# A change to a kernel

A Trainium2 kernel in raw Bass. Each change is traced through the code before it is run; then its result is given, and at the end why.

## The inputs

From the reference program:

~~~python
kernel_name = 'mk_conv_preact_d2_conv_nhwc768_c8d5a5'
~~~

The reference program's inputs, by name, type and shape:

~~~text
x: float32 [4, 32, 32, 768]
L0_conv_Wq: float32 [768, 768]
L0_conv_bq: float32 [768]
L0_conv_Wk: float32 [768, 768]
L0_conv_bk: float32 [768]
L0_conv_Wv: float32 [768, 768]
L0_conv_bv: float32 [768]
L0_conv_Wp: float32 [768, 768]
L0_conv_bp: float32 [768]
L0_conv_rel_h: float32 [63, 64]
L0_conv_rel_w: float32 [63, 64]
L1_conv_qkv_w: float32 [2304, 768]
L1_conv_out_w: float32 [768, 768]
~~~

## The kernel

This version passes the check below. Parts that the changes do not touch are left out, as marked.

~~~python
import concourse.bass as bass
from concourse import mybir
F32 = mybir.dt.float32
F32R = mybir.dt.float32r
ALU = mybir.AluOpType
ACT = mybir.ActivationFunctionType
AX = mybir.AxisListType
IMAGES, SIDE, CHANNELS, HEADS, LAYERS = 4, 32, 768, 12, 2
TOKENS = SIDE * SIDE
HEAD_DIM = CHANNELS // HEADS
CT = CHANNELS // 128
QT = TOKENS // 128
HALF = TOKENS // 2
CHUNK = 256
QK_CHUNKS, V_CHUNKS, O_CHUNKS = 6, 3, 3
CHUNKS = QK_CHUNKS + V_CHUNKS + O_CHUNKS
QK_TILES = 2 * CT
REL = 2 * SIDE - 1
GROUP = CHANNELS // 32
GROUP_SPAN = 3
EPS = 1e-5
REACH, RADIUS = 7, 3
P_SLOTS = 4
ORDER = [[0, 1, 2, 3, 4, 5, 6, 7], [0, 7, 1, 6, 2, 5, 3, 4]]
def centre(i):
    return min(max(i, RADIUS), SIDE - 1 - RADIUS)
def query_span(layer, key_tile):
    if layer == 0:
        return 0, TOKENS
    rows = range(4 * key_tile, 4 * key_tile + 4)
    near = [i for i in range(SIDE) if any(abs(centre(i) - r) <= RADIUS for r in rows)]
    return near[0] * SIDE, (near[-1] + 1) * SIDE
def key_span(query_tile):
    c = [centre(i) for i in range(4 * query_tile, 4 * query_tile + 4)]
    return (min(c) - RADIUS) * SIDE, (max(c) + RADIUS + 1) * SIDE
def group_blocks():
    return [(i, j) for j in range(GROUP_SPAN) for i in range(GROUP_SPAN) if abs(i - j) <= 1]
class Memory:
    def __init__(self, nc, at):
        self.nc, self.at = nc, at
    def put(self, name, shape, dtype=F32):
        size = 4
        for n in shape[1:]:
            size *= n
        t = self.nc.alloc_sbuf_tensor_at(name, shape, dtype, offset=self.at)
        self.at += (size + 31) // 32 * 32
        return t
def build(nc, x_in, w_in, bqk_in, scale_in, bv_in, bp_in, rel_in, onehot_in, mask_in, group_in,
# ... lines 49 to 54 left out
    k_hi = [m.put(f"k_hi{s}", [128, TOKENS], F32R) for s in range(2)]
    k_lo = [m.put(f"k_lo{s}", [128, TOKENS], F32R) for s in range(2)]
    q_max = [m.put(f"q_max{s}", [128, TOKENS], F32R) for s in range(2)]
# ... lines 58 to 68 left out
    mean_var = m.put("mean_var", [128, CT, 2])
    group_mv = m.put("group_mv", [128, CT, 2])
    shift2 = m.put("shift2", [128, 2, CT])
    variance = m.put("variance", [128, CT])
    power = m.put("power", [128, CT])
    rstd = m.put("rstd", [128, CT])
    max_part = m.put("max_part", [128, QT, 2])
    shared = m.at
    q_hi = [m.put(f"q_hi{s}", [128, TOKENS], F32R) for s in range(2)]
    q_lo = [m.put(f"q_lo{s}", [128, TOKENS], F32R) for s in range(2)]
    end = m.at
    m.at = shared
    w_hi1 = m.put("w_hi1", [128, CT, CHUNK], F32R)
# ... lines 82 to 89 left out
    m.at = shared
    prob = m.put("prob", [128, P_SLOTS, TOKENS])
    acc = [m.put(f"acc{s}", [128, TOKENS]) for s in range(2)]
    v_head = [m.put(f"v_head{s}", [128, QT, HEAD_DIM]) for s in range(2)]
    q_rel = m.put("q_rel", [128, TOKENS])
    max_cols = m.put("max_cols", [128, 64 + QT * 128], F32R)
    recip = m.put("recip", [128, HALF])
    stage = m.put("stage", [128, TOKENS])
    score = nc.alloc_psum_tensor("score", [128, 2, 2, HALF], F32)
    small = nc.alloc_psum_tensor("small", [128, 2, HALF], F32)
    head_out = nc.alloc_psum_tensor("head_out", [128, 2, HALF], F32)
    small_all = small[:, :, :].rearrange("p a b -> p (a b)")
    def sem(name):
        return nc.alloc_semaphore(name)
# ... lines 104 to 108 left out
    a_hi_ok, a_lo_ok, w_hi_ok, w_lo_ok = (sem(n) for n in ("a_hi_ok", "a_lo_ok", "w_hi_ok", "w_lo_ok"))
    qk_mm, qk_ok, v_mm, v_ok, o_mm, o_ok = (sem(n) for n in (
        "qk_mm", "qk_ok", "v_mm", "v_ok", "o_mm", "o_ok"))
    mask_ok, cols_zero, o_hi_ok, o_lo_ok = (sem(n) for n in ("mask_ok", "cols_zero", "o_hi_ok", "o_lo_ok"))
    q_rel_ok, v_head_ok, q_hi_ok, k_hi_ok, q_max_ok, q_lo_ok, k_lo_ok = (sem(n) for n in (
        "q_rel_ok", "v_head_ok", "q_hi_ok", "k_hi_ok", "q_max_ok", "q_lo_ok", "k_lo_ok"))
    pos_mm, pos_hi_ok, pos_lo_ok = sem("pos_mm"), sem("pos_hi_ok"), sem("pos_lo_ok")
    max_mm, max_part_ok, max_cols_ok, max_row_mm, max_row_ok = (sem(n) for n in (
        "max_mm", "max_part_ok", "max_cols_ok", "max_row_mm", "max_row_ok"))
    score_ok, prob_ok, pv_done, added, sum_mm, recip_ok, head_done = (sem(n) for n in (
        "score_ok", "prob_ok", "pv_done", "added", "sum_mm", "recip_ok", "head_done"))
    acc_zero, recip_used = sem("acc_zero"), sem("recip_used")
    passed = {e.engine: sem(f"passed_{n}") for n, e in (
        ("tensor", nc.tensor), ("vector", nc.vector), ("gpsimd", nc.gpsimd), ("sync", nc.sync))}
    START = {id(prob_ok): 2, id(pv_done): P_SLOTS, id(added): P_SLOTS, id(head_done): 2,
             id(sum_mm): 2, id(qk_ok): 4, id(o_mm): 5, id(w_hi_ok): 1, id(w_lo_ok): 1}
    def start(s):
        return START.get(id(s), 0)
    def head_rows(s):
        return slice(64 * s, 64 * s + 64)
    def pos_rows(s):
        return slice(64 - 64 * s, 128 - 64 * s)
    def max_row(s):
        return 64 - 64 * s
    class At:
        def __init__(self, image, layer, pair=None, slot=None):
            self.image, self.layer, self.pair, self.slot = image, layer, pair, slot
        def phases(self, per, extra):
            return self.image * (2 * per) + (self.layer * per + extra)
        def layer0(self, per, extra):
            return self.image * per + extra
        def heads(self, per, extra):
            return self.image * (2 * HEADS * per) + self.pair * (2 * per) + (
                (self.layer * HEADS + self.slot) * per + extra)
        def heads2(self, per0, per1, extra):
            per = per1 if self.layer else per0
            return self.image * (HEADS * (per0 + per1)) + self.pair * (2 * per) + (
                self.layer * HEADS * per0 + self.slot * per + extra)
        def heads0(self, per, extra):
            return self.image * (HEADS * per) + self.pair * (2 * per) + (self.slot * per + extra)
    def each_head(engine, image, layer, prepare, main):
        prepare(At(image, layer, 0, 0))
        main(At(image, layer, 0, 0), At(image, layer, 0, 1), True)
        with engine.Fori(0, HEADS // 2 - 1) as j:
            main(At(image, layer, j, 1), At(image, layer, j + 1, 0), False)
            main(At(image, layer, j + 1, 0), At(image, layer, j + 1, 1), False)
        main(At(image, layer, HEADS // 2 - 1, 1), None, False)
    N_SETUP = 11
    def wait_apart(engine, semaphore, count):
        engine.wait_ge(semaphore, count)
        engine.sem_inc(passed[engine.engine], 1)
    def wait_multiplied(engine, at, c):
        if c < QK_CHUNKS and c >= 0:
            engine.wait_ge(qk_mm, at.phases(4 * QK_CHUNKS, 4 * (c + 1)))
        elif c >= QK_CHUNKS and c < QK_CHUNKS + V_CHUNKS:
            engine.wait_ge(v_mm, at.phases(V_CHUNKS * QT, QT * (c - QK_CHUNKS + 1)))
        else:
            engine.wait_ge(o_mm, at.phases(2 * CT, 4 * (c % CHUNKS - (CHUNKS - O_CHUNKS) + 1)
                                           - (2 * CT if c < 0 else 0)) + start(o_mm))
    def max_steps(layer, t):
        return {4: [0, 1], 5: [2, 3], 6: [4, 5], 7: [6, 7]}.get(t, [])
    MAX_PER = [2 * QT, QT]
    with nc.Block() as block:
        @block.sync
        def _(sp):
            for dst, src in ((group, group_in), (rel, rel_in), (bqk, bqk_in), (scale, scale_in),
                             (bv, bv_in), (bp, bp_in)):
                sp.dma_start(dst[:], src).then_inc(const_in, 16)
            sp.dma_start(qk[:, 0, 0:128], ident_in).then_inc(const_in, 16)
            sp.dma_start(qk[:, 1, :], onehot_in).then_inc(const_in, 16)
            with sp.Fori(0, IMAGES) as image:
                wait_apart(sp, y_sent, image * (16 * CT) + 16)
                sp.dma_start(x[:, :, :], x_in[image]).then_inc(x_in_sem, 16)
                for layer in range(LAYERS):
                    at = At(image, layer)
                    for c in range(CHUNKS):
                        if c == QK_CHUNKS + V_CHUNKS:
                            wait_apart(sp, score_ok, at.phases(HEADS * QT, HEADS * QT))
                        sp.wait_ge(w_hi_ok, at.phases(CHUNKS, c) + start(w_hi_ok))
                        sp.wait_ge(w_lo_ok, at.phases(CHUNKS, c) + start(w_lo_ok))
                        sp.dma_start(raw[:, :, :].rearrange("p a b -> p (a b)"),
                                     w_in[layer, c]).then_inc(raw_in, 16)
                        if c == QK_CHUNKS + V_CHUNKS - 1 and layer == 1:
                            sp.wait_ge(v_ok, at.phases(V_CHUNKS * QT, V_CHUNKS * QT))
                            sp.dma_start(stage[:, :], mask_in).then_inc(stage_in, 16)
                for o in range(CT):
                    wait_apart(sp, o_ok, At(image, 1).phases(2 * CT, 2 * o + 2))
                    sp.dma_start(y_out[image, :, o, :], x[:, o, :]).then_inc(y_sent, 16)
            sp.wait_ge(y_sent, 16 * CT * IMAGES + 16)
        @block.gpsimd
        def _(gp):
            for s, n in ((prob_ok, 2), (pv_done, P_SLOTS), (added, P_SLOTS), (head_done, 2),
                         (sum_mm, 2), (qk_ok, 4), (o_mm, 5), (w_hi_ok, 1), (w_lo_ok, 1),
                         (y_sent, 16)):
                gp.sem_inc(s, n)
            with gp.Fori(0, IMAGES) as image:
                for layer in range(LAYERS):
                    at = At(image, layer)
                    gp.wait_ge(var_ok, at.phases(1, 1))
                    nc.gpsimd.tensor_tensor(rstd[:, :], variance[:, :], power[:, :],
                                            ALU.pow).then_inc(rstd_ok, 1)
                    wait_apart(gp, v_ok, at.phases(V_CHUNKS * QT, V_CHUNKS * QT))
                    nc.gpsimd.memset(max_cols[:, :].bitcast(F32), 0.0).then_inc(cols_zero, 1)
                    def prepare(h):
                        nc.gpsimd.tensor_copy(
                            v_head[h.slot][:, :, :],
                            v[:, :, bass.ds(h.pair * 128 + h.slot * 64, HEAD_DIM)]).then_inc(v_head_ok, 1)
                    def main(h, nxt, first):
                        if nxt is not None:
                            wait_apart(gp, pv_done, h.heads(QT, 0) + start(pv_done))
                            prepare(nxt)
                        total = acc[h.slot]
                        wait_apart(gp, sum_mm, h.heads(1, -1) + start(sum_mm))
                        if layer == 1:
                            nc.gpsimd.memset(total[:, :], 0.0).then_inc(acc_zero, 1)
                            gp.wait_ge(acc_zero, image * HEADS + (h.pair * 2 + (h.slot + 1)))
                        for t in range(QT):
                            a, b = query_span(layer, ORDER[layer][t])
                            if layer == 0 and t == 0:
                                continue
                            gp.wait_ge(prob_ok, h.heads(QT, t + 1) + start(prob_ok))
                            if t > 1 or (layer == 1 and t > 0):
                                gp.wait_ge(added, h.heads(QT, t) + start(added))
                            before = prob[:, 0, :] if layer == 0 and t == 1 else total[:, a:b]
                            nc.gpsimd.tensor_tensor(
                                total[:, a:b], before, prob[:, t % P_SLOTS, 0:b - a],
                                ALU.add).then_inc(added, 2 if layer == 0 and t == 1 else 1)
                    each_head(gp, image, layer, prepare, main)
        @block.scalar
        def _(act):
            def weight_hi(at, c):
                act.wait_ge(raw_in, at.phases(16 * CHUNKS, 16 * (c + 1)))
                wait_multiplied(act, at, c - 2)
                nc.scalar.activation(w_hi[c % 2][:, :, :], raw[:, :, :], ACT.Copy).then_inc(w_hi_ok, 1)
            with act.Fori(0, IMAGES) as image:
                for layer in range(LAYERS):
# ... lines 245 to 265 left out
                    def prepare(h, step):
                        rows, where = head_rows(h.slot), pos_rows(h.slot)
                        if step == 0:
                            if layer == 0:
                                nc.scalar.activation(q_rel[rows, :], qk[rows, h.pair, :],
                                                     ACT.Copy).then_inc(q_rel_ok, 1)
                            nc.scalar.activation(q_hi[h.slot][rows, :], qk[rows, h.pair, :],
                                                 ACT.Copy).then_inc(q_hi_ok, 1)
                        elif step == 1:
                            nc.scalar.activation(k_hi[h.slot][rows, :], qk[rows, h.pair + CT, :],
                                                 ACT.Copy).then_inc(k_hi_ok, 1)
                        elif step == 2:
                            nc.scalar.activation(q_max[h.slot][rows, :], qk[rows, h.pair, :],
                                                 ACT.Copy).then_inc(q_max_ok, 1)
                        elif layer == 0:
                            act.wait_ge(pos_mm, h.heads0(1, 1))
                            a = where.start
                            nc.scalar.activation(q_hi[h.slot][a:a + SIDE, :], small_all[a:a + SIDE, :],
                                                 ACT.Copy).then_inc(pos_hi_ok, 1)
                            nc.scalar.activation(
                                q_hi[h.slot][a + SIDE:a + 2 * SIDE, :].rearrange("p (h w) -> p w h", w=SIDE),
                                small_all[a + SIDE:a + 2 * SIDE, :].rearrange("p (w h) -> p w h", h=SIDE),
                                ACT.Copy).then_inc(pos_hi_ok, 1)
                    def main(h, nxt, first):
                        for t in range(QT):
                            a, b = query_span(layer, ORDER[layer][t])
                            act.wait_ge(score_ok, h.heads(QT, t + 1))
                            act.wait_ge(pv_done, h.heads(QT, t + 1 - P_SLOTS) + start(pv_done))
                            act.wait_ge(added, h.heads(QT, t + 1 - P_SLOTS) + start(added))
                            nc.scalar.activation(
                                prob[:, t % P_SLOTS, 0:b - a],
                                score[:, t % 2, :, :].rearrange("p a b -> p (a b)")[:, 0:b - a],
                                ACT.Exp).then_inc(prob_ok, 1)
                            if nxt is not None and t < 4:
                                prepare(nxt, t)
                    def prepare_all(h):
                        act.wait_ge(w_lo_ok, at.phases(CHUNKS, QK_CHUNKS + V_CHUNKS) + start(w_lo_ok))
                        for step in range(4):
                            prepare(h, step)
                    each_head(act, image, layer, prepare_all, main)
                    for i in range(CT):
                        act.wait_ge(head_done, at.phases(HEADS, HEADS) + start(head_done))
                        if layer == 0:
                            nc.scalar.activation(a_hi[:, i, :], qk[:, i, :], ACT.Identity,
                                                 bias=bv[:, i:i + 1]).then_inc(o_hi_ok, 1)
                        else:
                            nc.scalar.activation(a_hi[:, i, :], qk[:, i, :], ACT.Copy).then_inc(o_hi_ok, 1)
                        if i in (0, 1):
                            weight_hi(at, QK_CHUNKS + V_CHUNKS + i)
                    weight_hi(at, CHUNKS - 1)
        @block.vector
        def _(dve):
            def weight_lo(at, c, more=0, s=None):
                dve.wait_ge(w_hi_ok, more + at.phases(CHUNKS, c + 1) + start(w_hi_ok))
                s = c % 2
                nc.vector.tensor_tensor(w_lo[s][:, :, :], raw[:, :, :], w_hi[s][:, :, :].bitcast(F32),
                                        ALU.subtract).then_inc(w_lo_ok, 1)
            nc.vector.memset(ones[:, :], 1.0).then_inc(const_ok, 1)
            nc.vector.memset(power[:, :], -0.5).then_inc(const_ok, 1)
# ... lines 325 to 336 left out
            with dve.Fori(0, IMAGES) as image:
                for layer in range(LAYERS):
# ... lines 339 to 399 left out
                    def prepare(h, part):
                        rows, where, s = head_rows(h.slot), pos_rows(h.slot), h.slot
                        if part == 0:
                            dve.wait_ge(q_hi_ok, h.heads(1, 1))
                            nc.vector.tensor_tensor(q_lo[s][rows, :], qk[rows, h.pair, :],
                                                    q_hi[s][rows, :].bitcast(F32),
                                                    ALU.subtract).then_inc(q_lo_ok, 1)
                            dve.wait_ge(k_hi_ok, h.heads(1, 1))
                            nc.vector.tensor_tensor(k_lo[s][rows, :], qk[rows, h.pair + CT, :],
                                                    k_hi[s][rows, :].bitcast(F32),
                                                    ALU.subtract).then_inc(k_lo_ok, 1)
                        if part == 1 and layer == 0:
                            a = where.start
                            dve.wait_ge(pos_hi_ok, h.heads0(2, 1))
                            nc.vector.tensor_tensor(q_lo[s][a:a + SIDE, :], small_all[a:a + SIDE, :],
                                                    q_hi[s][a:a + SIDE, :].bitcast(F32),
                                                    ALU.subtract).then_inc(pos_lo_ok, 1)
                            dve.wait_ge(pos_hi_ok, h.heads0(2, 2))
                            a += SIDE
                            nc.vector.tensor_tensor(
                                q_lo[s][a:a + SIDE, :].rearrange("p (h w) -> p w h", w=SIDE),
                                small_all[a:a + SIDE, :].rearrange("p (w h) -> p w h", h=SIDE),
                                q_hi[s][a:a + SIDE, :].rearrange("p (h w) -> p w h", w=SIDE).bitcast(F32),
                                ALU.subtract).then_inc(pos_lo_ok, 1)
                        if part == 2:
                            n = 0
                            for t in range(QT):
                                for half in range(2 if layer == 0 else 1):
                                    dve.wait_ge(max_mm, h.heads2(*MAX_PER, n + 1))
                                    size = HALF if layer == 0 else key_span(t)[1] - key_span(t)[0]
                                    nc.vector.reduce_max(max_part[:, t, half:half + 1],
                                                         small[:, n % 2, 0:size], AX.X)\
                                        .then_inc(max_part_ok, 1)
                                    n += 1
                            dve.wait_ge(max_part_ok, h.heads2(*MAX_PER, n))
                            dst = max_cols[:, 64:].rearrange("p (t c) -> p t c", c=128)[:, :, 0]
                            if layer == 0:
                                nc.vector.tensor_tensor(dst, max_part[:, :, 0], max_part[:, :, 1],
                                                        ALU.max).then_inc(max_cols_ok, 1)
                            else:
                                nc.vector.tensor_copy(dst, max_part[:, :, 0]).then_inc(max_cols_ok, 1)
                            dve.wait_ge(max_row_mm, h.heads(1, 1))
                            r = max_row(s)
                            nc.vector.tensor_copy(q_max[s][r:r + 1, :], small_all[r:r + 1, :])\
                                .then_inc(max_row_ok, 1)
                    def normalise(h):
                        dve.wait_ge(sum_mm, h.heads(1, 1) + start(sum_mm))
                        nc.vector.reciprocal(recip[:, :], small[:, 0, :]).then_inc(recip_ok, 1)
                        dve.wait_ge(recip_ok, h.heads(1, 1))
                        rows = head_rows(h.slot)
                        for half in range(2):
                            part = head_rows(half)
                            last = nc.vector.tensor_tensor(
                                qk[rows, h.pair, half * HALF:(half + 1) * HALF],
                                head_out[part, h.slot, :], recip[part, :], ALU.mult)
                            last.then_inc(*((head_done, 1) if half else (recip_used, 1)))
                    def prepare_all(h):
                        dve.wait_ge(cols_zero, at.phases(1, 1))
                        for part in range(3):
                            prepare(h, part)
                    def main(h, nxt, first):
                        if nxt is not None:
                            prepare(nxt, 0)
                        if not first:
                            before = At(image, layer, h.pair if h.slot else h.pair - 1, 1 - h.slot)
                            normalise(before)
                        if nxt is not None:
                            prepare(nxt, 1)
                            prepare(nxt, 2)
                        else:
                            normalise(h)
# ... lines 471 to 495 left out
        def _(pe):
            def split_product(out, w, a, first, last):
                nc.tensor.matmul(out, w[0], a[0], start=first, stop=False)
                nc.tensor.matmul(out, w[0], a[1], start=False, stop=False)
                return nc.tensor.matmul(out, w[1], a[0], start=False, stop=last)
            pe.wait_ge(const_ok, N_SETUP)
            with pe.Fori(0, IMAGES) as image:
                for layer in range(LAYERS):
                    at = At(image, layer)
                    pe.wait_ge(mv_ok, at.phases(CT, CT))
                    def averages(bank, stats, width, done):
                        for j in range(CT):
                            from_tiles = [(n, i + j // GROUP_SPAN * GROUP_SPAN)
                                          for n, (i, k) in enumerate(blocks) if k == j % GROUP_SPAN]
                            for k, (n, i) in enumerate(from_tiles):
                                last = nc.tensor.matmul(small[:, bank, j * width:(j + 1) * width],
                                                        group[:, n, :], stats(i), start=(k == 0),
                                                        stop=(k == len(from_tiles) - 1))
                        last.then_inc(done, 1)
# ... lines 515 to 532 left out
                    for c in range(V_CHUNKS):
                        chunk, s = QK_CHUNKS + c, c % 2
                        pe.wait_ge(w_lo_ok, at.phases(CHUNKS, chunk + 1) + start(w_lo_ok))
                        for t in range(QT):
                            n = c * QT + t
                            if n < 4:
                                pe.wait_ge(qk_ok, at.phases(4 * QK_CHUNKS, 4 * QK_CHUNKS - 3 + n) + start(qk_ok))
                            else:
                                pe.wait_ge(v_ok, at.phases(V_CHUNKS * QT, n - 3))
                            tok = slice(t * 128, (t + 1) * 128)
                            for i in range(CT):
                                last = split_product(score[:, n // 2 % 2, n % 2, 0:CHUNK],
                                                     (a_hi[:, i, tok], a_lo[:, i, tok]),
                                                     (w_hi[s][:, i, :], w_lo[s][:, i, :]),
                                                     i == 0, i == CT - 1)
                            last.then_inc(v_mm, 1)
                    def position(h):
                        rows, a = head_rows(h.slot), pos_rows(h.slot).start
                        wait_apart(pe, q_rel_ok, h.heads0(1, 1))
                        by_row = q_rel[rows, :].rearrange("p (h w) -> p h w", w=SIDE)
                        for i in range(SIDE):
                            window = slice(SIDE - 1 - i, 2 * SIDE - 1 - i)
                            nc.tensor.matmul(small_all[a:a + SIDE, i * SIDE:(i + 1) * SIDE],
                                             rel[rows, 0, window], by_row[:, i, :], start=True, stop=True)
                            last = nc.tensor.matmul(small_all[a + SIDE:a + 2 * SIDE, i * SIDE:(i + 1) * SIDE],
                                                    rel[rows, 1, window], by_row[:, :, i],
                                                    start=True, stop=True)
                        last.then_inc(pos_mm, 1)
                    def maximum(h, tiles):
                        s = h.slot
                        for t in tiles:
                            if t == 0:
                                pe.wait_ge(q_hi_ok, h.heads(1, 1))
                                pe.wait_ge(k_hi_ok, h.heads(1, 1))
                                if layer == 0:
                                    pe.wait_ge(pos_lo_ok, h.heads0(2, 2))
                            for half in range(2 if layer == 0 else 1):
                                n = 2 * t + half if layer == 0 else t
                                a, b = (half * HALF, (half + 1) * HALF) if layer == 0 else key_span(t)
                                if n >= 2:
                                    pe.wait_ge(max_part_ok, h.heads2(*MAX_PER, n - 1))
                                nc.tensor.matmul(small[:, n % 2, 0:b - a],
                                                 q_hi[s][:, t * 128:(t + 1) * 128], k_hi[s][:, a:b],
                                                 start=True, stop=True).then_inc(max_mm, 1)
                    def maximum_row(h):
                        pe.wait_ge(max_cols_ok, h.heads(1, 1))
                        for t in range(QT):
                            a = t * 128 + 64 * h.slot
                            last = nc.tensor.matmul(small_all[:, t * 128:(t + 1) * 128],
                                                    max_cols[:, a:a + 128], ident[:, :],
                                                    start=True, stop=True)
                        last.then_inc(max_row_mm, 1)
                    def scores(h, step):
                        s, t = h.slot, ORDER[layer][step]
                        a, b = query_span(layer, t)
                        pe.wait_ge(prob_ok, h.heads(QT, step - 1) + start(prob_ok))
                        keys = slice(t * 128, (t + 1) * 128)
                        pieces = [(a, a + HALF), (a + HALF, b)] if b - a > HALF else [(a, b)]
                        if step == 0:
                            pe.wait_ge(q_lo_ok, h.heads(1, 1))
                        for w, x_, first, stop in ((k_hi, q_hi, True, False), (k_hi, q_lo, False, False),
                                                   (k_lo, q_max, False, True)):
                            if step == 0 and stop:
                                pe.wait_ge(k_lo_ok, h.heads(1, 1))
                                pe.wait_ge(q_max_ok, h.heads(1, 1))
                                pe.wait_ge(max_row_ok, h.heads(1, 1))
                            for n, (p, q) in enumerate(pieces):
                                last = nc.tensor.matmul(score[:, step % 2, n, 0:q - p], w[s][:, keys],
                                                        x_[s][:, p:q], start=first, stop=stop)
                        last.then_inc(score_ok, 1)
                    def values(h, step):
                        s = h.slot
                        steps = [step] if layer == 0 else [step - 1, step]
                        if step == 0 or (layer == 1 and step == 1):
                            pe.wait_ge(v_head_ok, h.heads(1, 1))
                            pe.wait_ge(head_done, h.heads(1, -1) + start(head_done))
                        pe.wait_ge(prob_ok, h.heads(QT, step + 1) + start(prob_ok))
                        for u in steps:
                            t = ORDER[layer][u]
                            a, b = query_span(layer, t)
                            for half in range(2):
                                p, q = max(a, half * HALF), min(b, (half + 1) * HALF)
                                if p >= q:
                                    continue
                                first = (u == 0 or (layer == 1 and u == 1))
                                last_u = QT - 1 if layer == 0 else QT - 1
                                out = head_out[head_rows(half), s, p - half * HALF:q - half * HALF]
                                last = nc.tensor.matmul(out, v_head[s][:, t, :],
                                                        prob[:, u % P_SLOTS, p - a:q - a],
                                                        start=first, stop=(u == last_u),
                                                        skip_group_check=(layer == 1))
                        last.then_inc(pv_done, len(steps))
                    def sums(h):
                        pe.wait_ge(added, h.heads(QT, QT) + start(added))
                        for half in range(2):
                            last = nc.tensor.matmul(small[head_rows(half), 0, :], ones[:, :],
                                                    acc[h.slot][:, half * HALF:(half + 1) * HALF],
                                                    start=True, stop=True)
                        last.then_inc(sum_mm, 1)
                    def prepare(h):
                        pe.wait_ge(v_ok, at.phases(V_CHUNKS * QT, V_CHUNKS * QT))
                        if layer == 0:
                            position(h)
                        else:
                            pe.wait_ge(mask_ok, image * 4 + 4)
                        maximum(h, range(QT))
                        maximum_row(h)
                    def main(h, nxt, first):
                        before = None
                        if not first:
                            before = At(image, layer, h.pair if h.slot else h.pair - 1, 1 - h.slot)
                        for t in range(QT):
                            scores(h, t)
                            if layer == 0:
                                if t > 0:
                                    values(h, t - 1)
                                elif before is not None:
                                    values(before, QT - 1)
                            elif t % 2 == 0:
                                if t > 0:
                                    values(h, t - 1)
                                elif before is not None:
                                    values(before, QT - 1)
                            if t == 1 and before is not None:
                                sums(before)
                            if nxt is None:
                                continue
                            if t == 2 and layer == 0:
                                if before is not None:
                                    pe.wait_ge(head_done, before.heads(1, 1) + start(head_done))
                                pe.wait_ge(max_row_ok, h.heads(1, 1))
                                position(nxt)
                            if t == 4 and layer == 1 and before is not None:
                                pe.wait_ge(head_done, before.heads(1, 1) + start(head_done))
                            maximum(nxt, max_steps(layer, t))
                        if nxt is not None:
                            maximum_row(nxt)
                        else:
                            values(h, QT - 1)
                            pe.wait_ge(head_done, before.heads(1, 1) + start(head_done))
                            sums(h)
                    each_head(pe, image, layer, prepare, main)
                    for n in range(2 * CT):
                        o, half = n // 2, n % 2
                        chunk = QK_CHUNKS + V_CHUNKS + o // 2
                        s, cols = chunk % 2, slice(o % 2 * 128, o % 2 * 128 + 128)
                        if n % 4 == 0:
                            pe.wait_ge(w_lo_ok, at.phases(CHUNKS, chunk + 1) + start(w_lo_ok))
                        if n >= 4:
                            pe.wait_ge(o_ok, at.phases(2 * CT, n - 3))
                        h = slice(half * HALF, (half + 1) * HALF)
                        for c in range(CT):
                            if n == 0:
                                pe.wait_ge(o_lo_ok, at.phases(CT, c + 1))
                            last = split_product(score[:, n // 2 % 2, n % 2, :],
                                                 (w_hi[s][:, c, cols], w_lo[s][:, c, cols]),
                                                 (a_hi[:, c, h], a_lo[:, c, h]), c == 0, c == CT - 1)
                        last.then_inc(o_mm, 1)
def kernel(**inputs):
    import numpy as np
# ... lines 693 to 695 left out
    def tiles(a):
        a = np.asarray(a)
        return np.ascontiguousarray(a.reshape(CT, 128, -1).transpose(1, 0, 2))
    def vector_tiles(a):
        return np.ascontiguousarray(np.asarray(a).reshape(-1, 128).T)
    def chunks(w):
        w = tiles(w)
        return [w[:, :, n:n + CHUNK].reshape(128, CT * CHUNK) for n in range(0, w.shape[2], CHUNK)]
# ... lines 704 to 737 left out
    args = [nc.dram_tensor(k, a.shape, mybir.dt.from_np(a.dtype), kind="ExternalInput").ap()
            for k, a in arrays.items()]
    y = nc.dram_tensor("y_t", (IMAGES, 128, CT, TOKENS), F32, kind="ExternalOutput").ap()
# ... lines 741 to 745 left out
~~~

## The check

Each version is built for the chip and then run in the instruction-level simulator with its race detector on. The run must end, and the outputs must be finite and agree with the reference within bounds. A version can fail by a data race, a semaphore race, a deadlock, NaN or inf, wrong values, a read of memory that it has not written, or a refusal by the build. The simulator fills memory that was never written with NaN and refuses most reads of bytes that still belong to an earlier tile.

## Change 1, to the kernel above

~~~diff
--- before.py
+++ after.py
@@ -72,7 +72,7 @@
     variance = m.put("variance", [128, CT])
     power = m.put("power", [128, CT])
     rstd = m.put("rstd", [128, CT])
-    max_part = m.put("max_part", [128, QT, 2])
+    max_part = m.put("max_part", [128, 2 * QT])
     shared = m.at
     q_hi = [m.put(f"q_hi{s}", [128, TOKENS], F32R) for s in range(2)]
     q_lo = [m.put(f"q_lo{s}", [128, TOKENS], F32R) for s in range(2)]
@@ -93,6 +93,7 @@
     v_head = [m.put(f"v_head{s}", [128, QT, HEAD_DIM]) for s in range(2)]
     q_rel = m.put("q_rel", [128, TOKENS])
     max_cols = m.put("max_cols", [128, 64 + QT * 128], F32R)
+    sums = m.put("sums", [128, HALF])
     recip = m.put("recip", [128, HALF])
     stage = m.put("stage", [128, TOKENS])
     score = nc.alloc_psum_tensor("score", [128, 2, 2, HALF], F32)
@@ -115,13 +116,14 @@
     pos_mm, pos_hi_ok, pos_lo_ok = sem("pos_mm"), sem("pos_hi_ok"), sem("pos_lo_ok")
     max_mm, max_part_ok, max_cols_ok, max_row_mm, max_row_ok = (sem(n) for n in (
         "max_mm", "max_part_ok", "max_cols_ok", "max_row_mm", "max_row_ok"))
+    max_row2_ok, sums_out = sem("max_row2_ok"), sem("sums_out")
     score_ok, prob_ok, pv_done, added, sum_mm, recip_ok, head_done = (sem(n) for n in (
         "score_ok", "prob_ok", "pv_done", "added", "sum_mm", "recip_ok", "head_done"))
     acc_zero, recip_used = sem("acc_zero"), sem("recip_used")
     passed = {e.engine: sem(f"passed_{n}") for n, e in (
         ("tensor", nc.tensor), ("vector", nc.vector), ("gpsimd", nc.gpsimd), ("sync", nc.sync))}
     START = {id(prob_ok): 2, id(pv_done): P_SLOTS, id(added): P_SLOTS, id(head_done): 2,
-             id(sum_mm): 2, id(qk_ok): 4, id(o_mm): 5, id(w_hi_ok): 1, id(w_lo_ok): 1}
+             id(sum_mm): 2, id(recip_ok): 1, id(qk_ok): 4, id(o_mm): 5, id(w_hi_ok): 1, id(w_lo_ok): 1}
     def start(s):
         return START.get(id(s), 0)
     def head_rows(s):
@@ -165,8 +167,11 @@
         else:
             engine.wait_ge(o_mm, at.phases(2 * CT, 4 * (c % CHUNKS - (CHUNKS - O_CHUNKS) + 1)
                                            - (2 * CT if c < 0 else 0)) + start(o_mm))
-    def max_steps(layer, t):
-        return {4: [0, 1], 5: [2, 3], 6: [4, 5], 7: [6, 7]}.get(t, [])
+    MAX_IN_STEP = [[0, 0, 0, 2, 3, 3, 4, 4], [0, 0, 0, 1, 2, 1, 2, 2]]
+    MAX_AFTER = {0: [], 1: [2], 2: [0, 2], 3: [0, 1, 2], 4: [0, 1, 2, 2]}
+    def max_turn(layer, t, part):
+        n = sum(MAX_IN_STEP[layer][:t])
+        return [n + k for k, p in enumerate(MAX_AFTER[MAX_IN_STEP[layer][t]]) if p == part]
     MAX_PER = [2 * QT, QT]
     with nc.Block() as block:
         @block.sync
@@ -198,7 +203,7 @@
         @block.gpsimd
         def _(gp):
             for s, n in ((prob_ok, 2), (pv_done, P_SLOTS), (added, P_SLOTS), (head_done, 2),
-                         (sum_mm, 2), (qk_ok, 4), (o_mm, 5), (w_hi_ok, 1), (w_lo_ok, 1),
+                         (sum_mm, 2), (recip_ok, 1), (qk_ok, 4), (o_mm, 5), (w_hi_ok, 1), (w_lo_ok, 1),
                          (y_sent, 16)):
                 gp.sem_inc(s, n)
             with gp.Fori(0, IMAGES) as image:
@@ -286,8 +291,18 @@
                                 q_hi[h.slot][a + SIDE:a + 2 * SIDE, :].rearrange("p (h w) -> p w h", w=SIDE),
                                 small_all[a + SIDE:a + 2 * SIDE, :].rearrange("p (w h) -> p w h", h=SIDE),
                                 ACT.Copy).then_inc(pos_hi_ok, 1)
+                    def sums_copy(h):
+                        act.wait_ge(sum_mm, h.heads(1, 1) + start(sum_mm))
+                        act.wait_ge(recip_ok, h.heads(1, 0) + start(recip_ok))
+                        nc.scalar.activation(sums[:, :], small[:, 0, :], ACT.Copy).then_inc(sums_out, 1)
                     def main(h, nxt, first):
+                        r = max_row(h.slot)
+                        act.wait_ge(max_row_mm, h.heads(1, 1))
+                        nc.scalar.activation(q_max[h.slot][r:r + 1, HALF:], small[r:r + 1, 1, :],
+                                             ACT.Copy).then_inc(max_row2_ok, 1)
                         for t in range(QT):
+                            if nxt is not None and t == 3:
+                                prepare(nxt, 3)
                             a, b = query_span(layer, ORDER[layer][t])
                             act.wait_ge(score_ok, h.heads(QT, t + 1))
                             act.wait_ge(pv_done, h.heads(QT, t + 1 - P_SLOTS) + start(pv_done))
@@ -296,8 +311,12 @@
                                 prob[:, t % P_SLOTS, 0:b - a],
                                 score[:, t % 2, :, :].rearrange("p a b -> p (a b)")[:, 0:b - a],
                                 ACT.Exp).then_inc(prob_ok, 1)
-                            if nxt is not None and t < 4:
+                            if nxt is not None and t < 3:
                                 prepare(nxt, t)
+                            if not first and t == 1:
+                                sums_copy(At(image, layer, h.pair if h.slot else h.pair - 1, 1 - h.slot))
+                        if nxt is None:
+                            sums_copy(h)
                     def prepare_all(h):
                         act.wait_ge(w_lo_ok, at.phases(CHUNKS, QK_CHUNKS + V_CHUNKS) + start(w_lo_ok))
                         for step in range(4):
@@ -422,30 +441,24 @@
                                 q_hi[s][a:a + SIDE, :].rearrange("p (h w) -> p w h", w=SIDE).bitcast(F32),
                                 ALU.subtract).then_inc(pos_lo_ok, 1)
                         if part == 2:
-                            n = 0
-                            for t in range(QT):
-                                for half in range(2 if layer == 0 else 1):
-                                    dve.wait_ge(max_mm, h.heads2(*MAX_PER, n + 1))
-                                    size = HALF if layer == 0 else key_span(t)[1] - key_span(t)[0]
-                                    nc.vector.reduce_max(max_part[:, t, half:half + 1],
-                                                         small[:, n % 2, 0:size], AX.X)\
-                                        .then_inc(max_part_ok, 1)
-                                    n += 1
-                            dve.wait_ge(max_part_ok, h.heads2(*MAX_PER, n))
+                            for n in range(MAX_PER[layer]):
+                                t = n // 2 if layer == 0 else n
+                                size = HALF if layer == 0 else key_span(t)[1] - key_span(t)[0]
+                                dve.wait_ge(max_mm, h.heads2(*MAX_PER, n + 1))
+                                nc.vector.reduce_max(max_part[:, n:n + 1], small[:, n % 2, 0:size],
+                                                     AX.X).then_inc(max_part_ok, 1)
+                            dve.wait_ge(max_part_ok, h.heads2(*MAX_PER, MAX_PER[layer]))
                             dst = max_cols[:, 64:].rearrange("p (t c) -> p t c", c=128)[:, :, 0]
                             if layer == 0:
-                                nc.vector.tensor_tensor(dst, max_part[:, :, 0], max_part[:, :, 1],
+                                both = max_part[:, :].rearrange("p (t k) -> p t k", k=2)
+                                nc.vector.tensor_tensor(dst, both[:, :, 0], both[:, :, 1],
                                                         ALU.max).then_inc(max_cols_ok, 1)
                             else:
-                                nc.vector.tensor_copy(dst, max_part[:, :, 0]).then_inc(max_cols_ok, 1)
-                            dve.wait_ge(max_row_mm, h.heads(1, 1))
-                            r = max_row(s)
-                            nc.vector.tensor_copy(q_max[s][r:r + 1, :], small_all[r:r + 1, :])\
-                                .then_inc(max_row_ok, 1)
+                                nc.vector.tensor_copy(dst, max_part[:, 0:QT]).then_inc(max_cols_ok, 1)
                     def normalise(h):
-                        dve.wait_ge(sum_mm, h.heads(1, 1) + start(sum_mm))
-                        nc.vector.reciprocal(recip[:, :], small[:, 0, :]).then_inc(recip_ok, 1)
-                        dve.wait_ge(recip_ok, h.heads(1, 1))
+                        dve.wait_ge(sums_out, h.heads(1, 1))
+                        nc.vector.reciprocal(recip[:, :], sums[:, :]).then_inc(recip_ok, 1)
+                        dve.wait_ge(recip_ok, h.heads(1, 1) + start(recip_ok))
                         rows = head_rows(h.slot)
                         for half in range(2):
                             part = head_rows(half)
@@ -458,6 +471,10 @@
                         for part in range(3):
                             prepare(h, part)
                     def main(h, nxt, first):
+                        r = max_row(h.slot)
+                        dve.wait_ge(max_row_mm, h.heads(1, 1))
+                        nc.vector.tensor_copy(q_max[h.slot][r:r + 1, 0:HALF], small[r:r + 1, 0, :])\
+                            .then_inc(max_row_ok, 1)
                         if nxt is not None:
                             prepare(nxt, 0)
                         if not first:
@@ -558,22 +575,18 @@
                                                     rel[rows, 1, window], by_row[:, :, i],
                                                     start=True, stop=True)
                         last.then_inc(pos_mm, 1)
-                    def maximum(h, tiles):
-                        s = h.slot
-                        for t in tiles:
-                            if t == 0:
-                                pe.wait_ge(q_hi_ok, h.heads(1, 1))
-                                pe.wait_ge(k_hi_ok, h.heads(1, 1))
-                                if layer == 0:
-                                    pe.wait_ge(pos_lo_ok, h.heads0(2, 2))
-                            for half in range(2 if layer == 0 else 1):
-                                n = 2 * t + half if layer == 0 else t
-                                a, b = (half * HALF, (half + 1) * HALF) if layer == 0 else key_span(t)
-                                if n >= 2:
-                                    pe.wait_ge(max_part_ok, h.heads2(*MAX_PER, n - 1))
-                                nc.tensor.matmul(small[:, n % 2, 0:b - a],
-                                                 q_hi[s][:, t * 128:(t + 1) * 128], k_hi[s][:, a:b],
-                                                 start=True, stop=True).then_inc(max_mm, 1)
+                    def maximum(h, n):
+                        s, t = h.slot, (n // 2 if layer == 0 else n)
+                        a, b = (n % 2 * HALF, (n % 2 + 1) * HALF) if layer == 0 else key_span(t)
+                        if n == 0:
+                            pe.wait_ge(q_hi_ok, h.heads(1, 1))
+                            pe.wait_ge(k_hi_ok, h.heads(1, 1))
+                            if layer == 0:
+                                pe.wait_ge(pos_lo_ok, h.heads0(2, 2))
+                        if n >= 2:
+                            pe.wait_ge(max_part_ok, h.heads2(*MAX_PER, n - 1))
+                        nc.tensor.matmul(small[:, n % 2, 0:b - a], q_hi[s][:, t * 128:(t + 1) * 128],
+                                         k_hi[s][:, a:b], start=True, stop=True).then_inc(max_mm, 1)
                     def maximum_row(h):
                         pe.wait_ge(max_cols_ok, h.heads(1, 1))
                         for t in range(QT):
@@ -582,24 +595,26 @@
                                                     max_cols[:, a:a + 128], ident[:, :],
                                                     start=True, stop=True)
                         last.then_inc(max_row_mm, 1)
-                    def scores(h, step):
+                    def scores(h, step, part):
                         s, t = h.slot, ORDER[layer][step]
                         a, b = query_span(layer, t)
-                        pe.wait_ge(prob_ok, h.heads(QT, step - 1) + start(prob_ok))
                         keys = slice(t * 128, (t + 1) * 128)
                         pieces = [(a, a + HALF), (a + HALF, b)] if b - a > HALF else [(a, b)]
-                        if step == 0:
-                            pe.wait_ge(q_lo_ok, h.heads(1, 1))
-                        for w, x_, first, stop in ((k_hi, q_hi, True, False), (k_hi, q_lo, False, False),
-                                                   (k_lo, q_max, False, True)):
-                            if step == 0 and stop:
-                                pe.wait_ge(k_lo_ok, h.heads(1, 1))
-                                pe.wait_ge(q_max_ok, h.heads(1, 1))
-                                pe.wait_ge(max_row_ok, h.heads(1, 1))
+                        if part == 0:
+                            pe.wait_ge(prob_ok, h.heads(QT, step - 1) + start(prob_ok))
+                            if step == 0:
+                                pe.wait_ge(q_lo_ok, h.heads(1, 1))
+                        elif step == 0:
+                            pe.wait_ge(k_lo_ok, h.heads(1, 1))
+                            pe.wait_ge(q_max_ok, h.heads(1, 1))
+                            pe.wait_ge(max_row_ok, h.heads(1, 1))
+                            pe.wait_ge(max_row2_ok, h.heads(1, 1))
+                        for w, x_ in (((k_lo, q_max),) if part else ((k_hi, q_hi), (k_hi, q_lo))):
                             for n, (p, q) in enumerate(pieces):
                                 last = nc.tensor.matmul(score[:, step % 2, n, 0:q - p], w[s][:, keys],
-                                                        x_[s][:, p:q], start=first, stop=stop)
-                        last.then_inc(score_ok, 1)
+                                                        x_[s][:, p:q], start=(x_ is q_hi), stop=(part == 1))
+                        if part == 1:
+                            last.then_inc(score_ok, 1)
                     def values(h, step):
                         s = h.slot
                         steps = [step] if layer == 0 else [step - 1, step]
@@ -635,41 +650,37 @@
                             position(h)
                         else:
                             pe.wait_ge(mask_ok, image * 4 + 4)
-                        maximum(h, range(QT))
-                        maximum_row(h)
+                        for n in range(MAX_PER[layer]):
+                            maximum(h, n)
                     def main(h, nxt, first):
                         before = None
                         if not first:
                             before = At(image, layer, h.pair if h.slot else h.pair - 1, 1 - h.slot)
+                        def maxima(t, part):
+                            if nxt is not None:
+                                for n in max_turn(layer, t, part):
+                                    maximum(nxt, n)
                         for t in range(QT):
-                            scores(h, t)
-                            if layer == 0:
-                                if t > 0:
-                                    values(h, t - 1)
-                                elif before is not None:
+                            scores(h, t, 0)
+                            if t == 0:
+                                maximum_row(h)
+                                if before is not None:
                                     values(before, QT - 1)
-                            elif t % 2 == 0:
-                                if t > 0:
-                                    values(h, t - 1)
-                                elif before is not None:
-                                    values(before, QT - 1)
+                            maxima(t, 0)
+                            scores(h, t, 1)
+                            maxima(t, 1)
+                            if t > 0 and (layer == 0 or t % 2 == 0):
+                                values(h, t - 1)
+                            maxima(t, 2)
                             if t == 1 and before is not None:
                                 sums(before)
-                            if nxt is None:
-                                continue
-                            if t == 2 and layer == 0:
+                            if t == 2:
                                 if before is not None:
-                                    pe.wait_ge(head_done, before.heads(1, 1) + start(head_done))
-                                pe.wait_ge(max_row_ok, h.heads(1, 1))
-                                position(nxt)
-                            if t == 4 and layer == 1 and before is not None:
-                                pe.wait_ge(head_done, before.heads(1, 1) + start(head_done))
-                            maximum(nxt, max_steps(layer, t))
-                        if nxt is not None:
-                            maximum_row(nxt)
-                        else:
+                                    pe.wait_ge(sums_out, before.heads(1, 1))
+                                if nxt is not None and layer == 0:
+                                    position(nxt)
+                        if nxt is None:
                             values(h, QT - 1)
-                            pe.wait_ge(head_done, before.heads(1, 1) + start(head_done))
                             sums(h)
                     each_head(pe, image, layer, prepare, main)
                     for n in range(2 * CT):
~~~

### Trace

1. Hunks in order.
- `max_part` becomes `[128, 2 * QT]`, the same 64 bytes.
- `sums` is added in SBUF, `[128, HALF]`, 2048 bytes, moving `recip` and `stage` up.
- Semaphores `max_row2_ok` and `sums_out` are new, and `recip_ok` gets start value 1 in both START and the gpsimd list.
- `max_steps` becomes `MAX_IN_STEP`, `MAX_AFTER` and `max_turn`.
- Scalar: `sums_copy` (reads `small` bank 0), a row copy of `small` bank 1 into `q_max`, and `prepare(nxt, 3)` moved ahead of exp 3.
- Vector: flat `max_part` indexing, the row copy cut to bank 0 and moved to the head of `main`, and `normalise` reading `sums`.
- Tensor: `maximum` takes one n, `maximum_row(h)` moves to step 0 of `main(h)`, `scores` splits in two parts, and the `head_done` waits and the `max_row_ok` wait before `position` go.

2. Do the turns cover every maximum? Layer 0: 0+0+0+2+3+3+4+4 = 16 = `MAX_PER[0]`. Layer 1: 1+2+1+2+2 = 8. Layer 0, t=3 starts at n=0: list [0,2] gives n=0 in part 0 and n=1 in part 2. At t=6, n starts at 8: [0,1,2,2] gives 8, 9, 10, 11. At t=7 it gives 12 to 15. The lists are sorted, so n rises in issue order. `max_part` column n=2t+half matches the `(t k)` view with k=2, and layer 1 uses columns 0:8.

3. `maximum_row(h)` overwrites both banks of `small`. Who still reads them? The reducers of h finish before `max_cols_ok`, which it waits for. The Scalar read of the previous sums finished before `sums_out`, waited at t=2 of the preceding `main`. Position readers finish before `pos_lo_ok`, waited at n=0. This write is ordered.

4. Row readers: Vector reads `small[r, 0]` and Scalar reads `small[r, 1]`, different banks, both after `max_row_mm >= idx+1`. `scores(h, 0, 1)` waits for `max_row_ok` and `max_row2_ok` at idx+1, and every later write to `small` by the tensor engine (sums at t=1, position at t=2, maxima from t=3) follows in its program order. That replaces the removed wait before `position`. For slot 0, r=64; for slot 1, r=0; both start on a quadrant. Scalar reading PSUM and writing SBUF is legal, and ACT already writes this F32R buffer.

5. Does the row write hit a `q_max[s]` still being read? Its last readers are part 1 of head idx-2. `maximum_row(h)` comes later on the tensor queue, where matmuls complete in program order, so `max_row_mm` covers them. Rows written by `prepare` step 2 are the other half, and `q_max_ok` is waited too.

6. Sums. At t=1 `sums(before)` writes bank 0 and increments `sum_mm`. Scalar, after exp 1, waits for it and copies, incrementing `sums_out`. Tensor at t=2 waits `sums_out >= before idx+1` before `position` and before any maximum, since turns at t=0,1,2 are empty. In the last head, t=2 covers `before`, then `sums(h)` runs with bank 0 free. No bank collision appears: during the copy the tensor engine touches only `score` and `head_out`, and Vector touches no `small`.

7. `sums` reuse: the Scalar wait is `recip_ok >= idx + 1` with start 1, so idx reciprocals have finished. idx 0 needs 1, given by gpsimd; idx 5 needs 6. Vector then waits idx+2 for its own reciprocal, which needs both the start increment and the reciprocal. Could the first reciprocal satisfy the idx 0 Scalar wait instead? It waits for `sums_out`, which follows that wait, so no.

8. The name `sums`: the tensor engine's block defines `def sums(h)` locally, inside that function only. Scalar and Vector resolve the SBUF tensor from `build`. `sums` is written in full, 512 columns by 128 rows, before Vector reads it.

9. Deadlock, steady trip, layer 0. Tensor: scores(0,0), row waits `max_cols_ok(h)`, produced in Vector's previous `main`. Vector copies bank 0, Scalar bank 1 before exp 0. Then values(before,7) needs exp 7 of before, issued earlier. Scalar exps 0 and 1 give `q_hi_ok`, `k_hi_ok`; Vector finishes part 0. sums(before) waits `added`, which gpsimd reaches without new waits. Scalar copies; Vector normalises; tensor issues position after values(h,1), which needs exp 1 only. Scalar after exp 2 waits `pos_mm` and delivers `pos_hi_ok`; Vector gives `pos_lo_ok`; maximum 0 goes on. No cycle.
 Scalar's exp 3 waits for score 3, behind maximum 0 on the tensor queue, and `prepare(nxt, 3)` precedes that exp, so placing it first is what keeps this open.

10. First and last trips. The first `prepare` issues all maxima, each n>=2 gated by `max_part_ok`; the row then comes in `main` t=0. Vector's `prepare_all` no longer waits for `max_row_mm`, so it does not block. Layer 1's first head has `before` None and nothing to copy. Last head: values(h,7), sums, Scalar `sums_copy(h)` after the loop, Vector's second `normalise`. The `sum_mm` and `sums_out` counts use `heads(1,1)`. Closed.

11. Split groups: part 0 has start on the q_hi matmul and stop False on all; part 1 stops. Between them only `small` and `head_out` are written, other banks, so no `first_mm` clears the score bits. Readers get `score_ok` only in part 1. The `prob_ok` wait precedes the first write.

12. Removed `head_done` waits. `head_out` slot reuse is still held by `values` step 0/1 waiting `head_done` for idx-2. Does `recip` lose protection? Reciprocal(idx) overwrites what the products of idx-1 read. In layer 0 the non-final `sums(idx)` follows values(idx+1,0), which waits for `head_done` of idx-1. In layer 1, `values` at t=2 comes after `sums` at t=1, and for the last head of either layer no wait names it. `sums_out` and `recip_ok` prove only the reciprocal of idx-1.

13. That leaves a write after a read on one engine. Vector is strict FIFO, and the Trainium skill says the next operation is held until the pipe empties, while warning that this does not make a read after write safe. The hazard here is the opposite one: the earlier instruction reads `recip`, the later overwrites it. Reads stream ahead of the next instruction's writes in a FIFO datapath, and the reciprocal's result is still waited for through `recip_ok`. Data is not harmed; whether the detector demands a semaphore is the residue of doubt.

14. Other reuse on Vector: `max_part` for nxt is rewritten after `max_mm(nxt)`, behind the tensor's `max_cols_ok(h)` wait. `max_cols` is rewritten after those maxima, behind `maximum_row(h)`. `q_lo[s]` follows `q_hi_ok(nxt)`, after exp 0 of h, thus after all scores of before.

15. Space: growth is 2048 bytes, and the full total is partly left out. The aliased region's other users are left out too; `sums` is last read before `head_done`, the same point as `recip`.

16. Weighing: no certain fault was found. The riskiest new access is Scalar's read of `small` bank 0 in `sums_copy`, closed by `pe.wait_ge(sums_out, before.heads(1, 1))`. The only possible fault is the same-engine reuse of `recip` in step 13, which would show as a data race. The forecast is a pass.

Verdict before the run: it passes the check (chance of passing: 77 in 100).

### Result

The version failed with a data race.

~~~text
RaceCondition: Single-core race (core 0)
WRITE(recip_93) without proper synchronization with prior op READ(recip_93) which is DVE instruction #374, but this WRITE is only synchronized with DVE instructions through #373.
Prior Instruction I-2518 : DVE TensorTensor wait:S[recip_ok]>=R[DVE_tmp_1876] out=[dt.float32@qk_50_set+5120:[[12288, 64], [1, 512]]] in=[dt.float32@head_out_set:[[1024, 64], [1, 512]], dt.float32@recip_93_set:[[512, 64], [1, 512]]] op=AluOpType.mult  update:S[recip_used]++1
[cut]
~~~

## Why change 1 failed

Another version passed the same check. Against the failing version:

~~~diff
--- before.py
+++ after.py
@@ -457,6 +457,7 @@
                                 nc.vector.tensor_copy(dst, max_part[:, 0:QT]).then_inc(max_cols_ok, 1)
                     def normalise(h):
                         dve.wait_ge(sums_out, h.heads(1, 1))
+                        dve.wait_ge(head_done, h.heads(1, 0) + start(head_done))
                         nc.vector.reciprocal(recip[:, :], sums[:, :]).then_inc(recip_ok, 1)
                         dve.wait_ge(recip_ok, h.heads(1, 1) + start(recip_ok))
                         rows = head_rows(h.slot)
~~~

The race is on `recip`, in the last head of a layer. There `main` has `nxt` None, so Vector runs `normalise(before)` and then `normalise(h)`. The prior read increments `recip_used` and writes `qk` at +5120 = 5·1024. That makes it the half-0 product of pair 5, slot 0; the writer is likely the reciprocal of slot 1 (index 11).

That reciprocal waits only for `sums_out`. Scalar's copy before it waited for `recip_ok` at 11 + 1, with start 1. This proves 11 reciprocals, the last being likely #373, but not the products after it.

The passing kernel had `pe.wait_ge(head_done, before.heads(1, 1) + start(head_done))` before `sums(h)`, and `normalise` then waited for `sum_mm`. The change deletes it.

The repair waits for `head_done` at 11 + 2, with start 2: eleven heads finished. The increment sits on the half-1 product, after #374, so the wait restores the order.

The checker's rule, from the message, is that Vector's queue order alone does not order a write after a read. On a chip, the Trainium skill's model of held Vector instructions applies. The half-1 product reads `recip` from partition 64 and the reciprocal reads `sums` from partition 0, so the reciprocal starts only after earlier Vector instructions finish. By that model only the checker objects; not run.

The trace in hindsight. Step 12 found the place: "for the last head of either layer no wait names it." Step 13 then dismissed it with "Reads stream ahead of the next instruction's writes in a FIFO datapath", for which it had no source. It left the checker as a "residue of doubt", though a race under the detector is itself a failure. The kernel shows that queue order is not relied on for a read after write on Vector: it places `dve.wait_ge(recip_ok, ...)` between the reciprocal and the products that read it. The deleted `head_done` wait stood immediately before the final `sums(h)`.

Step 13 also cited the drain without the skill's caveat that an instruction that is not held starts earlier; the start quadrants decide that here.

Step 12 left layer 1's middle heads unresolved too. There `prepare(nxt, 2)` follows the products, and Vector waits for its own `max_part_ok`, which likely covers them. Step 16 therefore should have ranked a certain race in the last head.

To carry over. When a change removes a cross-engine wait, follow each single buffer that one Vector instruction reads and a later one overwrites, especially in the last trip where intervening waited work disappears. The checker wants a semaphore there even on one queue.
